# Moving the first early gate/up tile of the FFN into the attention chunk loop, with a new PSUM bank plan and weight-split schedule

A Trainium2 kernel in raw Bass, reviewed for correctness before it was run.

## The reference

~~~python
import numpy as np
import jax
import jax.numpy as jnp
def _softmax(x, axis=-1):
    return jax.nn.softmax(x, axis=axis)
def _gelu(x):
    return jax.nn.gelu(x, approximate=True)
def _silu(x):
    return jax.nn.silu(x)
def _sigmoid(x):
    return jax.nn.sigmoid(x)
def _layernorm(x, axis=-1, eps=1e-05):
    m = jnp.mean(x, axis=axis, keepdims=True)
    v = jnp.var(x, axis=axis, keepdims=True)
    return (x - m) / jnp.sqrt(v + eps)
def _scatter_add(tgt, idx, src, axis=0):
    return tgt.at[idx].add(src)
def _segment_sum(src, seg, n):
    return jax.ops.segment_sum(src, seg, n)
kernel_name = 'mk_seq_preln_d1_jaxref_r8_99ad74'
def setup_inputs(seed: int=0):
    np.random.seed(seed)
    _w = jnp.asarray
    def _L0_attn_setup():
        import jax, jax.numpy as jnp
        import numpy as np
        import math
        HIDDEN = 512
        NUM_HEADS = 32
        HEAD_DIM = HIDDEN // NUM_HEADS
        SCALE = 1.0 / HEAD_DIM
        def _alibi_slopes(n_heads: int) -> np.ndarray:
            cp2 = 2 ** math.floor(math.log2(n_heads))
            base = 2 ** (-2 ** (-(math.log2(cp2) - 3)))
            slopes = base ** np.arange(1, cp2 + 1, dtype=np.float32)
            if cp2 != n_heads:
                extra_base = 2 ** (-2 ** (-(math.log2(2 * cp2) - 3)))
                n_rem = min(cp2, n_heads - cp2)
                extra = extra_base ** np.arange(1, 1 + 2 * n_rem, 2, dtype=np.float32)
                slopes = np.concatenate([slopes, extra])
            return slopes.astype(np.float32)
        key = jax.random.key(seed)
        k1, k2, k3, k4, k5 = jax.random.split(key, 5)
        B, S = (2, 256)
        return {'hidden_states': jax.random.normal(k1, (B, S, HIDDEN), dtype=jnp.float32), 'w_attn': jax.random.normal(k2, (HIDDEN, 3 * HIDDEN), dtype=jnp.float32) * 0.02, 'b_attn': jnp.zeros((3 * HIDDEN,), dtype=jnp.float32), 'w_proj': jax.random.normal(k3, (HIDDEN, HIDDEN), dtype=jnp.float32) * 0.02, 'b_proj': jnp.zeros((HIDDEN,), dtype=jnp.float32)}
    _L0_attn_in = _L0_attn_setup()
    def _L0_ffn_setup():
        import jax, jax.numpy as jnp
        import numpy as np
        HIDDEN = 512
        INTER = 1376
        key = jax.random.key(seed)
        k0, k1, k2, k3 = jax.random.split(key, 4)
        scale_h = 1.0 / np.sqrt(HIDDEN)
        scale_i = 1.0 / np.sqrt(INTER)
        return {'x': jax.random.normal(k0, (4, 32, HIDDEN), dtype=jnp.float32), 'w_gate': jax.random.normal(k1, (INTER, HIDDEN), dtype=jnp.float32) * scale_h, 'w_up': jax.random.normal(k2, (INTER, HIDDEN), dtype=jnp.float32) * scale_h, 'w_down': jax.random.normal(k3, (HIDDEN, INTER), dtype=jnp.float32) * scale_i}
    _L0_ffn_in = _L0_ffn_setup()
    _d = {'L0_attn_hidden_states': _L0_attn_in['hidden_states'], 'L0_attn_w_attn': _L0_attn_in['w_attn'], 'L0_attn_b_attn': _L0_attn_in['b_attn'], 'L0_attn_w_proj': _L0_attn_in['w_proj'], 'L0_attn_b_proj': _L0_attn_in['b_proj'], 'L0_ffn_w_gate': _L0_ffn_in['w_gate'], 'L0_ffn_w_up': _L0_ffn_in['w_up'], 'L0_ffn_w_down': _L0_ffn_in['w_down']}
    _x0 = _d['L0_attn_hidden_states']
    _d['L0_attn_hidden_states'] = jax.random.normal(jax.random.fold_in(jax.random.key(seed), 1), (4, 512, 512), dtype=_x0.dtype)
    del _x0
    return _d
def reference(L0_attn_hidden_states, L0_attn_w_attn, L0_attn_b_attn, L0_attn_w_proj, L0_attn_b_proj, L0_ffn_w_gate, L0_ffn_w_up, L0_ffn_w_down):
    def _L0_attn_ref(hidden_states, w_attn, b_attn, w_proj, b_proj):
        import jax, jax.numpy as jnp
        import numpy as np
        import math
        HIDDEN = 512
        NUM_HEADS = 32
        HEAD_DIM = HIDDEN // NUM_HEADS
        SCALE = 1.0 / HEAD_DIM
        def _alibi_slopes(n_heads: int) -> np.ndarray:
            cp2 = 2 ** math.floor(math.log2(n_heads))
            base = 2 ** (-2 ** (-(math.log2(cp2) - 3)))
            slopes = base ** np.arange(1, cp2 + 1, dtype=np.float32)
            if cp2 != n_heads:
                extra_base = 2 ** (-2 ** (-(math.log2(2 * cp2) - 3)))
                n_rem = min(cp2, n_heads - cp2)
                extra = extra_base ** np.arange(1, 1 + 2 * n_rem, 2, dtype=np.float32)
                slopes = np.concatenate([slopes, extra])
            return slopes.astype(np.float32)
        B, S, _ = hidden_states.shape
        H, D = (NUM_HEADS, HEAD_DIM)
        qkv = hidden_states @ w_attn + b_attn
        q, k, v = jnp.split(qkv, 3, axis=-1)
        q = q.reshape(B, S, H, D)
        k = k.reshape(B, S, H, D)
        v = v.reshape(B, S, H, D)
        scores = jnp.einsum('bqhd,bkhd->bhqk', q, k) * SCALE
        slopes = jnp.asarray(_alibi_slopes(H))
        pos = jnp.arange(S)
        rel = pos[None, :] - pos[:, None]
        bias = slopes[:, None, None] * rel[None, :, :]
        causal = rel <= 0
        scores = jnp.where(causal[None, None], scores + bias[None], -jnp.inf)
        attn = jax.nn.softmax(scores, axis=-1)
        out = jnp.einsum('bhqk,bkhd->bqhd', attn, v).reshape(B, S, HIDDEN)
        return out @ w_proj + b_proj
    def _L0_ffn_ref(x, w_gate, w_up, w_down):
        import jax, jax.numpy as jnp
        import numpy as np
        HIDDEN = 512
        INTER = 1376
        gate = jax.nn.silu(jnp.einsum('bsh,ih->bsi', x, w_gate))
        up = jnp.einsum('bsh,ih->bsi', x, w_up)
        return jnp.einsum('bsi,hi->bsh', gate * up, w_down)
    x = L0_attn_hidden_states
    x = x + _L0_attn_ref(_layernorm(x, axis=-1), L0_attn_w_attn, L0_attn_b_attn, L0_attn_w_proj, L0_attn_b_proj)
    x = x + _L0_ffn_ref(_layernorm(x, axis=-1), L0_ffn_w_gate, L0_ffn_w_up, L0_ffn_w_down)
    return x
_drawn_inputs = setup_inputs
def setup_inputs(seed=0):
    import zlib
    import numpy as np
    out = dict(_drawn_inputs(seed))
    spreads = {'L0_attn_b_attn': (0.0, 0.1), 'L0_attn_b_proj': (0.0, 0.1)}
    factors = {}
    for name, (base, spread) in spreads.items():
        noise = np.random.default_rng([zlib.crc32(name.encode()), seed]).standard_normal(out[name].shape)
        drawn = base * np.exp(spread * noise) if base else spread * noise
        out[name] = jnp.asarray(drawn.astype(out[name].dtype))
    for name, factor in factors.items():
        out[name] = (out[name] * factor).astype(out[name].dtype)
    return out
~~~

## The kernel before

This version passed the check below.

Parts that the change does not touch are left out, as marked.

~~~python
from contextlib import ExitStack
import numpy as np
import concourse.bass as bass
from concourse import mybir
F32 = mybir.dt.float32
F32R = mybir.dt.float32r
BF16 = mybir.dt.bfloat16
ACT = mybir.ActivationFunctionType
ALU = mybir.AluOpType
AX = mybir.AxisListType
P = 128
B, S, D = 4, 512, 512
H, HD = 32, 16
F = 1376
KT = D // P
TT = S // P
HG = P // HD
G = H // HG
NQ = H // 4
QG = NQ // G
SLOTS = 4
FT = (F + P - 1) // P
EPS = 1e-5
NEG = -1e30
Q_TERM = (0, 1, 2, 0, 1, 0)
K_TERM = (0, 0, 0, 1, 1, 2)
TERMS = len(Q_TERM)
ROW_X = TERMS * HD
K_MAX = ROW_X + 1
K_SUM = ROW_X + 5
FINE = 32
N_FINE = S // FINE - 1
K_EXP = K_SUM + N_FINE
T_TILES, S_TILES = ((0,), (1, 3), (2,)), ((3,), (2,), (0, 1))
WIDE = (512, 512, 256)
COL0 = (0, 512, 1024)
NBLK = sum(WIDE) // P
PT_RING = 6
VH = HD + 1
HEADS, CHUNKS, GROUPS = B * H, B * NQ, B * G
AHEAD = 8
CB = CHUNKS // B
EARLY = 4
MADE = ((("V", 2, 0), ("V", 3, 0)), (("Q", 3, 0), ("K", 3, 0)), (("P", 0, -1), ("P", 1, -1)), (("P", 2, -1), ("P", 3, -1)),
        (("Q", 0, 1), ("K", 0, 1)), (("Q", 1, 1), ("K", 1, 1)), (("V", 0, 1), ("V", 1, 1)), (("Q", 2, 1), ("K", 2, 1)))
MADE_BANK = ((5, 7), (5, 7), (7, 5), (5, 7), (5, 7), (5, 7), (5, 7), (5, 7))
TOKENS_AT = {2: ((0, 5), (1, 5)), 3: ((2, 7), (3, 7))}
# ... lines 48 to 60 left out
SEQ = tile_sequence()
TILE_AT = {tile: n for n, (tile, _) in enumerate(SEQ)}
BY_ACT = "TQKV"
BY_DVE = "TQKP"
def act_reads(*tile):
    return sum(kind in BY_ACT for (kind, _, _), _ in SEQ[:TILE_AT[tile] + 1])
def dve_reads(*tile):
    return sum(kind in BY_DVE for (kind, _, _), _ in SEQ[:TILE_AT[tile] + 1])
def tiles_done(*tile):
# ... lines 70 to 103 left out
def moments(dve, stats, mv, moments_ready):
    for t in range(TT):
        last = dve.bn_aggr(mv[:, t, :], stats[:, t, :])
    last.then_inc(moments_ready, 1)
def normalise(dve, src, dst, mv, rstd, moments_ready, rstd_ready, count):
    dve.wait_ge(moments_ready, count)
    dve.wait_ge(rstd_ready, count)
    for t in range(TT):
        last = dve.tensor_scalar(dst[:, t, :], src[:, t, :], mv[:, t, 0:1], rstd[:, t:t + 1], ALU.subtract, ALU.mult)
    return last
def inverse_deviation(pool, mv, rstd, minus_half, moments_ready, var_ready, rstd_ready, count):
    pool.wait_ge(moments_ready, count)
# ... lines 116 to 126 left out
def kernel_body(nc, x_d, wqkv_d, bqkv_d, wproj_d, bproj_d, wgu_d, wd_d, qx_d, kx_d, out_d):
    with ExitStack() as whole:
        bank = [whole.enter_context(nc.psum_tensor(f"bank{i}", [P, 512], F32)) for i in range(8)]
        ident = whole.enter_context(nc.sbuf_tensor("ident", [P, P], F32))
        minus_half = whole.enter_context(nc.sbuf_tensor("minus_half", [P, TT], F32))
        fT_hi = whole.enter_context(nc.sbuf_tensor("fT_hi", [P, KT, S], F32R))
        fT_lo = whole.enter_context(nc.sbuf_tensor("fT_lo", [P, KT, S], F32R))
        xt = whole.enter_context(nc.sbuf_tensor("xt", [P, TT, D], F32))
        wgu_early = [xt[:, 2 * i:2 * i + 2, :].rearrange("p c (k m) -> p c k m", k=KT) for i in range(2)]
        w_hi = whole.enter_context(nc.sbuf_tensor("w_hi", [P, KT * 3 * D], F32R))
        w_lo = whole.enter_context(nc.sbuf_tensor("w_lo", [P, KT * 3 * D], F32R))
        n = EARLY * 2 * KT * P
        wgu_e_hi, wgu_e_lo = [w[:, 0:n].rearrange("p (f c k m) -> p f c k m", f=EARLY, c=2, k=KT) for w in (w_hi, w_lo)]
        gu_hi, gu_lo = [w[:, n:n + EARLY * S].rearrange("p (f s) -> p f s", f=EARLY) for w in (w_hi, w_lo)]
        early_in = [whole.enter_context(nc.semaphore(f"early_in{i}")) for i in range(2)]
        x1_stored = [whole.enter_context(nc.semaphore(f"x1_stored{i}")) for i in range(2)]
        tokens_dram = nc.dram_tensor("tokens_dram", [B, TT, P, D], F32, kind="Internal").ap()
        attention(nc, x_d, wqkv_d, bqkv_d, wproj_d, bproj_d, qx_d, kx_d, tokens_dram, bank, ident, minus_half, fT_hi, fT_lo,
                  xt, wgu_d, wgu_early, early_in, x1_stored, w_hi, w_lo, wgu_e_hi, wgu_e_lo, gu_hi, gu_lo)
        ffn(nc, tokens_dram, wgu_d, wd_d, out_d, bank, ident, minus_half, fT_hi, fT_lo, wgu_early, early_in,
            x1_stored, wgu_e_hi, wgu_e_lo, gu_hi, gu_lo, w_hi, w_lo)
def attention(nc, x_d, wqkv_d, bqkv_d, wproj_d, bproj_d, qx_d, kx_d, tokens_dram, bank, ident, minus_half, fT_hi, fT_lo,
              xt, wgu_d, wgu_early, early_in, x1_stored, w_hi, w_lo, wgu_e_hi, wgu_e_lo, gu_hi, gu_lo):
    x_v = x_d.rearrange("b (t p) d -> b t p d", p=P)
    stack_dram = nc.dram_tensor("stack_dram", [2, GROUPS, TERMS, P, S], BF16, kind="Internal").ap()
    slopes_dram = nc.dram_tensor("slopes_dram", [3, H, S], BF16, kind="Internal").ap()
    k_rows_dram = nc.dram_tensor("k_rows_dram", [K_EXP - ROW_X, S], BF16, kind="Internal").ap()
    q_rows_dram = nc.dram_tensor("q_rows_dram", [N_FINE, S], BF16, kind="Internal").ap()
    inv_dram = nc.dram_tensor("inv_dram", [GROUPS, HG, S], F32, kind="Internal").ap()
    pv_dram = nc.dram_tensor("pv_dram", [GROUPS, QG * P, S], F32, kind="Internal").ap()
    with ExitStack() as ctx:
        def sb(name, shape, dt=F32):
            return ctx.enter_context(nc.sbuf_tensor(name, shape, dt))
        def sem(name):
            return ctx.enter_context(nc.semaphore(name))
# ... lines 162 to 178 left out
        wgu_raw += wgu_early
        silu = scratch[:, 0:2 * S].rearrange("p (f s) -> p f s", f=2)
        gu = scratch[:, 2 * S:4 * S].rearrange("p (f s) -> p f s", f=2)
        q_st = sb("q_st", [P, SLOTS, 4, S], BF16)
        k_st = sb("k_st", [P, SLOTS, 4, S], BF16)
# ... lines 184 to 229 left out
        act_read = sem("act_read")
        dve_read = sem("dve_read")
        p2_done = sem("p2_done")
        p3_done = sem("p3_done")
# ... lines 234 to 249 left out
        inv_stored = sem("inv_stored")
        attn_in = sem("attn_in")
        attn_ready = sem("attn_ready")
        attn_hi = sem("attn_hi")
        attn_split = sem("attn_split")
        xr_biased = sem("xr_biased")
        raw_in = [sem(f"raw_in{f}") for f in range(EARLY)]
        early_hi_done = sem("early_hi_done")
        early_lo_done = sem("early_lo_done")
        gate_done = sem("early_gate_done")
        up_done = sem("early_up_done")
        silu_done = sem("early_silu_done")
        gu_done = sem("early_gu_done")
        gu_hi_done = sem("early_gu_hi_done")
        gu_lo_done = sem("early_gu_lo_done")
        GATE_BANK = (3, 5)
        block = ctx.enter_context(nc.Block())
        QU = 3 * 4
        STACK_INCS = 3 * 16
        HALVES = 2
        HS = S // HALVES
        PARTS_INCS = 3 * 16
        LAST = GROUPS - 1
        def sums_of(c):
            return c // 2 - 1 if c % 2 == 0 and c >= 2 else None
        def loaded_at(c):
            at = {1: (-1, 3), 3: (0, 0), 5: (0, 1), 7: (0, 2)}.get(c % CB)
            return group_of(c, at)
        def divided_at(c):
            at = {1: (-1, 3), 4: (0, 0), 6: (0, 1), 7: (0, 2)}.get(c % CB)
            return group_of(c, at)
# ... lines 281 to 317 left out
        def _(sp):
# ... lines 319 to 396 left out
            def store_tokens(b, t):
                sp.wait_ge(dve_read, dve_reads("P", b, t))
                sp.dma_start(tokens_dram[b, t], xr(b, t)).then_inc(x1_stored[t % 2], 16)
            store_parts("Q", 0, 0)
# ... lines 401 to 408 left out
            for c in range(CHUNKS):
# ... lines 410 to 445 left out
                if c == CHUNKS - 1:
                    for i in range(2):
                        sp.wait_ge(early_lo_done, 2 * (i + 3))
                        sp.dma_start(wgu_early[i], wgu_d[EARLY + i]).then_inc(early_in[i], 16)
                if cb == 5:
# ... lines 451 to 536 left out
        def _(act):
# ... lines 538 to 542 left out
            def transposed_hi(b, k):
                act.wait_ge(tile_done, tiles_done("T", b, k))
                act.copy(fT_hi[:, k, :], bank[tile_bank("T", b, k)][:, :]).then_inc(act_read, 1)
            def first_part(kind, b, g):
                c, n = "QK".index(kind), group_made(b, g)
# ... lines 548 to 551 left out
            def second_part(kind, b, g):
                c = "QK".index(kind)
                act.wait_ge(dve_read, dve_reads(kind, b, g))
                act.copy(part[:, c, 1, :], rest[:, :]).then_inc(p2_done, 1)
            def copy_values(b, t):
# ... lines 557 to 589 left out
                               bias=bias_qkv[:, 2 * G + g:2 * G + g + 1]).then_inc(attn_hi, 1)
            def place_maxima(c):
                n = 4 * TT
                act.wait_ge(m_copied, c + 1)
                for a in range(2):
                    row = ROW_X + 1 + 2 * a
                    act.dma_start(q_st[row:row + 1, c % SLOTS, :, :].rearrange("p h (t n) -> p (h t) n", n=P),
                                  mt[a * n:(a + 1) * n, c % 2, :]).then_inc(m_placed[c % 2], 16)
            def weight_hi(f, c):
                act.wait_ge(raw_in[f], 16)
                act.copy(wgu_e_hi[:, f, c, :, :], wgu_raw[f][:, c, :, :]).then_inc(early_hi_done, 1)
            def gate(f):
                act.wait_ge(gate_done, f + 1)
                act.wait_ge(early_lo_done, 2 * EARLY)
                need(act, gu_done, f - 1)
                act.activation(silu[:, f % 2, :], bank[GATE_BANK[f % 2]][:, :], ACT.Silu).then_inc(silu_done, 1)
            def high(f):
                act.wait_ge(gu_done, f + 1)
                act.copy(gu_hi[:, f, :], gu[:, f % 2, :]).then_inc(gu_hi_done, 1)
            for k in range(KT):
                if k == 2:
                    first_weights_hi(KT - 1)
                transposed_hi(0, k)
            act.wait_ge(wv_in, 16)
            act.copy(wqkv_hi[:, :, 2 * D:3 * D], wqkv_raw[:, :, 2 * D:3 * D]).then_inc(w_hi_done, 1)
            act.wait_ge(bias_in, 16)
            for kind in "QK":
                first_part(kind, 0, 0)
                second_part(kind, 0, 0)
            act.wait_ge(wproj_in, 16)
            act.copy(wproj_hi[:, :, :], wproj_raw[:, :, :]).then_inc(w_hi_done, 1)
# ... lines 621 to 628 left out
            for c in range(CHUNKS):
                for i in range(4):
# ... lines 631 to 641 left out
                        for tile in made(c - 1)[1:]:
                            if tile[0] == "K":
                                second_part(*tile)
                    if highs(c, i) is not None:
                        attention_hi(*highs(c, i))
                    exponential(h, 2)
                    if tokens_at(c, i) is not None:
                        transposed_hi(*tokens_at(c, i))
                    if i == 0 and c > 0:
                        copy_pv(c - 1)
                    if i == 1 and c + 1 < CHUNKS:
                        place_maxima(c + 1)
                    if i == 2:
                        for tile in made(c)[:1]:
                            read_tile(*tile)
                    if c in (CHUNKS - 4, CHUNKS - 3):
                        weight_hi(2 * (c - CHUNKS + 4) + i // 2, i % 2)
            attention_hi(*highs(CHUNKS, 0))
            copy_pv(CHUNKS - 1)
            gate(0)
            high(0)
            for i in range(HALVES):
                attention_hi(LAST, i)
            for f in range(1, EARLY):
                gate(f)
                high(f)
        @block.vector
        def _(dve):
            first_steps = [0]
            def first_step(ins):
                first_steps[0] += 1
                ins.then_inc(w_split_v, 1)
# ... lines 674 to 679 left out
            for t in range(TT):
                dve.wait_ge(x_in[t], 16)
                last = statistics(dve, xt, stats, t)
            first_step(last)
            moments(dve, stats, mv, moments_ready)
            dve.wait_ge(rows_in, 48)
# ... lines 686 to 693 left out
            def transposed_lo(b, k):
                dve.wait_ge(act_read, act_reads("T", b, k))
                dve.tensor_tensor(fT_lo[:, k, :], bank[tile_bank("T", b, k)][:, :], fT_hi[:, k, :].bitcast(F32),
                                  ALU.subtract).then_inc(dve_read, 1)
            def remainder(kind, b, g):
                c, n = "QK".index(kind), group_made(b, g)
                dve.wait_ge(act_read, act_reads(kind, b, g))
                need(dve, p3_done, 2 * n + c)
                dve.scalar_tensor_tensor(out=rest[:, :], in0=bank[tile_bank(kind, b, g)][:, :],
                                         scalar=bias_qkv[:, c * G + g:c * G + g + 1], in1=part[:, c, 0, :],
                                         op0=ALU.add, op1=ALU.subtract).then_inc(dve_read, 1)
            def add_projection(b, t):
                dve.wait_ge(tile_done, tiles_done("P", b, t))
                dve.wait_ge(xr_biased, b * TT + t + 1)
                dve.tensor_tensor(xr(b, t), bank[tile_bank("P", b, t)][:, :], xr(b, t), ALU.add).then_inc(dve_read, 1)
            def read_tile(kind, b, i):
                if kind in "QK":
# ... lines 711 to 713 left out
            def block_maxima(h, k):
# ... lines 715 to 720 left out
                for t in S_TILES[k]:
                    n = (t + 1) * P
                    last = dve.tensor_tensor_reduce(bank[k][:, at:at + n], bank[k][:, at:at + n], mask_qk[:, S - n:S], 1.0, NEG,
                                                    ALU.add, ALU.max, mx[:, h % 4, t:t + 1])
                    at += n
                last.then_inc(s_maxed, 1)
            def row_maxima(c):
                dve.wait_ge(s_maxed, QU * (c + 1))
# ... lines 729 to 754 left out
            def token_statistics(b, t):
                dve.wait_ge(x_in[t], (b + 1) * 16)
                last = statistics(dve, xt, stats, t)
                if t == TT - 1:
                    step(last)
                    moments(dve, stats, mv, moments_ready)
            def normalise_tokens(b, t):
                dve.wait_ge(moments_ready, b + 1)
                dve.wait_ge(rstd_ready, b + 1)
                dve.tensor_scalar(xt[:, t, :], xt[:, t, :], mv[:, t, 0:1], rstd[:, t:t + 1], ALU.subtract,
                                  ALU.mult).then_inc(normed, 1)
            def weight_lo(f, c):
                dve.wait_ge(early_hi_done, 2 * f + c + 1)
                dve.tensor_tensor(wgu_e_lo[:, f, c, :, :], wgu_raw[f][:, c, :, :], wgu_e_hi[:, f, c, :, :].bitcast(F32),
                                  ALU.subtract).then_inc(early_lo_done, 1)
            def gated(f):
                dve.wait_ge(silu_done, f + 1)
                dve.wait_ge(up_done, f + 1)
                need(dve, gu_hi_done, f - 1)
                dve.tensor_tensor(gu[:, f % 2, :], bank[GATE_BANK[f % 2] + 1][:, :], silu[:, f % 2, :],
                                  ALU.mult).then_inc(gu_done, 1)
                dve.wait_ge(gu_hi_done, f + 1)
                dve.tensor_tensor(gu_lo[:, f, :], gu[:, f % 2, :], gu_hi[:, f, :].bitcast(F32),
                                  ALU.subtract).then_inc(gu_lo_done, 1)
            for k in range(KT):
                if k % 2 == 0:
                    first_weights_lo(2 + k // 2)
                transposed_lo(0, k)
            assert first_steps[0] == qk_split_count()
            dve.wait_ge(bias_in, 16)
            dve.wait_ge(w_hi_done, KT + 1)
            first_step(dve.tensor_tensor(wqkv_lo[:, :, 2 * D:3 * D], wqkv_raw[:, :, 2 * D:3 * D],
                                         wqkv_hi[:, :, 2 * D:3 * D].bitcast(F32), ALU.subtract))
            assert first_steps[0] == v_split_count()
            remainder("Q", 0, 0)
# ... lines 790 to 802 left out
            for c in range(CHUNKS):
                for i in range(4):
# ... lines 805 to 830 left out
                    if i == 1:
                        for kind, b, t in made(c - 1)[1:]:
                            if (kind, t) == ("P", 3):
                                add_projection(b, t)
                    for a, half in lows(c, i):
                        attention_lo(a, half)
                    if tokens_at(c, i) is not None:
                        transposed_lo(*tokens_at(c, i))
                    if i == 3 and c + 2 < CHUNKS:
                        row_maxima(c + 2)
                    if statistics_at(c) is not None:
                        for t in ((0,), (1, 2), (3,), ())[i]:
                            token_statistics(statistics_at(c), t)
                    if normalised_at(c) is not None:
                        normalise_tokens(normalised_at(c), i)
                    if c in (CHUNKS - 3, CHUNKS - 2):
                        weight_lo(2 * (c - CHUNKS + 3) + i // 2, i % 2)
            for i in range(HALVES):
                for a, half in lows(CHUNKS, i):
                    attention_lo(a, half)
            gated(0)
            invert_sums(0)
            step(invert_sums(1))
            divide(LAST, 0)
            invert_sums(2)
            attention_lo(LAST, 0)
            step(invert_sums(3))
            divide(LAST, 1)
            attention_lo(LAST, 1)
            gated(1)
            gated(2)
            for t in range(TT):
# ... lines 863 to 865 left out
        def _(pe):
            pe.wait_ge(masks_made, 3)
            def free(*tile):
                before = before_in_bank(*tile)
                if before is not None:
                    if before[0] in BY_ACT:
                        pe.wait_ge(act_read, act_reads(*before))
                    if before[0] in BY_DVE:
                        pe.wait_ge(dve_read, dve_reads(*before))
                return bank[tile_bank(*tile)]
            def transpose_tokens(b, k):
                pe.wait_ge(normed, TT * b + 1)
                out = free("T", b, k)
                for t in range(TT):
                    last = pe.transpose(out[:, t * P:(t + 1) * P], xt[:, t, k * P:(k + 1) * P], ident[:, :])
                last.then_inc(tile_done, 1)
            def project(kind, b, i, lo=0, hi=3 * KT):
                out = free(kind, b, i) if lo == 0 else bank[tile_bank(kind, b, i)]
                first = (kind, b, i) == ("Q", 0, 0)
                if lo == 0 and kind in "QKV" and not first:
                    pe.wait_ge(dve_read, dve_reads("T", b, KT - 1))
                if lo == 0 and (kind, b) == ("P", B - 1):
                    pe.wait_ge(s_maxed, 3 * HEADS)
                for p in range(lo, hi):
                    k, n = p // 3, p % 3
                    if kind == "P":
# ... lines 892 to 894 left out
                        a, w = ((aT_hi, wproj_hi), (aT_hi, wproj_lo), (aT_lo, wproj_hi))[n]
                        last = pe.matmul(out[:, :], a[:, k, at], w[:, k, :], start=(p == 0), stop=(p == 3 * KT - 1))
                    elif kind == "V":
                        at = slice(i * P, (i + 1) * P)
                        a, w = ((fT_hi, wqkv_hi), (fT_hi, wqkv_lo), (fT_lo, wqkv_hi))[n]
                        last = pe.matmul(out[:, :], a[:, k, at], w[:, k, 2 * D:3 * D], start=(p == 0),
                                         stop=(p == 3 * KT - 1))
                    else:
                        at = "QK".index(kind) * D + i * P
                        w, a = ((wqkv_hi, fT_hi), (wqkv_hi, fT_lo), (wqkv_lo, fT_hi))[n]
                        if first and n == 0:
                            pe.wait_ge(dve_read, dve_reads("T", b, k))
                        if first and n == 2 and k < 2:
                            pe.wait_ge(w_split, k + 1)
                        if first and n == 2 and k >= 2:
                            pe.wait_ge(w_split_v, k)
                        last = pe.matmul(out[:, :], w[:, k, at:at + P], a[:, k, :], start=(p == 0),
                                         stop=(p == 3 * KT - 1))
                if hi == 3 * KT:
                    last.then_inc(tile_done, 1)
            def between(c, lo, hi):
                tiles = made(c)
                if c >= CHUNKS - 2:
                    k = c - (CHUNKS - 2)
                    for p in range(lo, min(hi, 3 * TT)):
                        project("P", B - 1, p // 3, 3 * k + p % 3, 3 * k + p % 3 + 1)
                elif tiles:
                    if lo < 3 * KT:
                        project(*tiles[0], lo, min(hi, 3 * KT))
                    if hi > 3 * KT:
                        project(*tiles[1], max(lo - 3 * KT, 0), hi - 3 * KT)
            def scores(h, k):
                if h >= HEADS:
                    return
                c, s = h // 4, h // 4 % SLOTS
                if h == 0 and k == 0:
                    pe.wait_ge(k_rows_in, 32)
                    pe.wait_ge(dve_read, dve_reads("T", 0, KT - 1))
                if h % 4 == 0 and k == 0:
                    pe.wait_ge(stacked[s], (c // SLOTS + 1) * STACK_INCS)
                need(pe, s_maxed, 3 * h + k - 2)
                at = 0
                for t in S_TILES[k]:
                    n = (t + 1) * P
                    last = pe.matmul(bank[k][:, at:at + n], q_st[0:K_MAX, s, h % 4, t * P:(t + 1) * P],
                                     k_st[0:K_MAX, s, h % 4, 0:n], start=True, stop=True)
                    at += n
                last.then_inc(s_done, 1)
            def transpose_maxima(c):
                need(pe, pv_copied, c - 1)
# ... lines 945 to 947 left out
            def shifted_scores(h, k):
# ... lines 949 to 955 left out
                for t in T_TILES[k][::-1]:
                    n = S - t * P
                    at = S - P if t == 3 else 0
                    last = pe.matmul(bank[3 + u % 2][:, at:at + n], k_st[0:K_EXP, s, h % 4, t * P:(t + 1) * P],
                                     q_st[0:K_EXP, s, h % 4, t * P:S], start=True, stop=True)
                last.then_inc(t_done, 1)
            def weigh_values(c, tiles):
                b = c // CB
                for t in tiles:
                    if t == 0:
                        pe.wait_ge(masked, 8 * c + 7)
                        pe.wait_ge(act_read, act_reads("V", b, TT - 1))
                        pe.wait_ge(m_copied, min(c + 2, CHUNKS))
                    if t == 1:
                        pe.wait_ge(masked, 8 * c + 8)
                    at = (0, 4 * P, 8 * P, 7 * P)[t]
                    n = S - t * P
                    for j in range(4):
                        v = ((b % 2 * TT + t) * H + (4 * c + j) % H) * VH
                        last = pe.matmul(bank[6][32 * j:32 * j + 32, t * P:S], v_all[:, v:v + 2 * HD],
                                         pt[:, (4 * c + j) % PT_RING, at:at + n], start=(t == 0), stop=(t == 2))
                    if t == 2:
                        last.then_inc(pv_done, 1)
            for k in range(KT):
                transpose_tokens(0, k)
            project("Q", 0, 0)
            project("K", 0, 0)
            pe.wait_ge(w_split_v, v_split_count())
            project("V", 0, 0)
            project("V", 0, 1)
            project("Q", 0, 1)
            project("K", 0, 1)
            for h in range(AHEAD):
                for k in range(3):
                    scores(h, k)
                    at = 9 * (h % 4) // 3 + k
                    project("QK"[h // 4], 0, 2, at, at + 1)
                if h == 5:
                    transpose_maxima(0)
            for c in range(CHUNKS):
                for i in range(4):
                    h = 4 * c + i
                    for k in range(3):
                        scores(h + AHEAD, k)
                        if (i, k) == (1, 1) and c + 1 < CHUNKS:
                            transpose_maxima(c + 1)
                        if (i, k) == (1, 2) and tokens_at(c, 1) is not None:
                            transpose_tokens(*tokens_at(c, 1))
                        shifted_scores(h, k)
                        if i > 0 and k < 2:
                            between(c, 8 * (i - 1) + 4 * k, 8 * (i - 1) + 4 * k + 4)
                        if (i, k) == (0, 1) and c > 0:
                            weigh_values(c - 1, (0, 1, 3, 2))
                        if (i, k) == (0, 1) and tokens_at(c, 0) is not None:
                            transpose_tokens(*tokens_at(c, 0))
            def gate_up(f):
                if f == 0:
                    pe.wait_ge(early_lo_done, 2 * EARLY)
                    pe.wait_ge(dve_read, dve_reads("T", B, KT - 1))
                    pe.wait_ge(exp_done, 3 * HEADS)
                if f == 1:
                    pe.wait_ge(dve_read, dve_reads("P", B - 2, TT - 1))
                    pe.wait_ge(pv_copied, CHUNKS)
                need(pe, gu_done, f - 1)
                for c, done in enumerate((gate_done, up_done)):
                    exact_product(pe, bank[GATE_BANK[f % 2] + c],
                                  [(wgu_e_hi[:, f, c, k, :], wgu_e_lo[:, f, c, k, :], fT_hi[:, k, :], fT_lo[:, k, :])
                                   for k in range(KT)]).then_inc(done, 1)
            def project_block(k):
                for t in range(TT):
                    project("P", B - 1, t, 3 * k, 3 * k + 3)
            weigh_values(CHUNKS - 1, (0, 1, 3, 2))
            gate_up(0)
            project_block(2)
            gate_up(1)
            gate_up(2)
            project_block(3)
            gate_up(3)
def qk_split_count():
    return 1 + KT - 2
def v_split_count():
    return qk_split_count() + 1
def exact_product(pe, out, operands, start=True, stop=True):
    passes = [p for a_hi, a_lo, b_hi, b_lo in operands for p in ((a_hi, b_hi), (a_hi, b_lo), (a_lo, b_hi))]
    for i, (a, c) in enumerate(passes):
        last = pe.matmul(out[:, :], a, c, start=(start and i == 0), stop=(stop and i == len(passes) - 1))
    return last
def ffn(nc, tokens_dram, wgu_d, wd_d, out_d, bank, ident, minus_half, hT_hi, hT_lo, wgu_early, early_in, x1_stored,
        wgu_e_hi, wgu_e_lo, gu_hi, gu_lo, w_hi, w_lo):
    out_v = out_d.rearrange("b (t p) d -> b t p d", p=P)
    RAW, RAW_DOWN, GU, WD = 2, 3, EARLY, 4
    PLAIN = EARLY + 1
    TILES = [(0, EARLY)] + [(1, f) for f in range(PLAIN)]
    UNITS = [(0, f) for f in range(PLAIN, FT)] + [(1, f) for f in range(FT)]
    FIRST = FT - PLAIN
    DOWNS = [(0, f) for f in range(FT - 1)] + [(1, 0), (0, FT - 1)] + [(1, f) for f in range(1, FT)]
    DOWNS += [(b + 2, f) for b, f in DOWNS]
    PAIR = 2 * FT
    BEHIND = {u: EARLY + u for u in range(FIRST)} | {u: PAIR + u - FIRST - 1 for u in range(FIRST + 1, len(UNITS))}
    END = {FIRST - 1: FT, len(UNITS) - 1: PAIR + FT}
    DOWN_BANK = ((0, 1, 2, 3), (7, 6, 4, 5), (4, 5, 6, 7), (2, 1, 3, 0))
    T_BANK = (6, 7, 4, 5)
# ... lines 1058 to 1066 left out
    with ExitStack() as ctx:
        def sb(name, shape, dt=F32):
            return ctx.enter_context(nc.sbuf_tensor(name, shape, dt))
        def sem(name):
            return ctx.enter_context(nc.semaphore(name))
        plain_hi = sb("plain_hi", [P, 2, KT, P], F32R)
        plain_lo = sb("plain_lo", [P, 2, KT, P], F32R)
        def tile_weights(f, c, k):
            return (wgu_e_hi[:, f, c, k, :], wgu_e_lo[:, f, c, k, :]) if f < EARLY else (plain_hi[:, c, k, :], plain_lo[:, c, k, :])
        def place(w, u):
            at = u % 2 * 2 * 2 * KT * P
# ... lines 1078 to 1133 left out
        summed = sem("summed")
        silu_done = sem("silu_done")
        even_done = sem("even_done")
        odd_done = sem("odd_done")
# ... lines 1138 to 1245 left out
        def _(act):
# ... lines 1247 to 1260 left out
            def tile_gate(i):
                b, f = TILES[i]
                act.wait_ge(tile_done, 2 * i + 1)
                if i >= 2:
                    act.wait_ge(odd_done, i - 2) if i > 2 else act.wait_ge(even_done, 1)
                act.activation(gates[:, i % 2, :], bank[4 + 2 * (i % 2)][:, :], ACT.Silu).then_inc(silu_done, 1)
            def weights_hi(u):
                if u >= len(UNITS):
# ... lines 1269 to 1273 left out
                act.wait_ge(raw_in[(u + 1) % RAW], 16 * ((u + 1) // RAW + 1))
                raw, hi = wgu_raw[(u + 1) % RAW], place(w_hi, u)
                act.copy(hi[:, A11:A12 + 1, :, :].rearrange("p o k m -> p (o k) m"), raw[:, 0, :, :])
                act.copy(hi[:, A22, :, :], raw[:, 1, 2:4, :]).then_inc(w_hi_done, 1)
            def weight_sums_hi(u):
                if u >= len(UNITS):
# ... lines 1280 to 1320 left out
            for u in range(len(UNITS)):
# ... lines 1322 to 1325 left out
                act.wait_ge(summed, 7 * u + 1)
                act.activation(gates[:, 0, :], gates[:, 0, :], ACT.Silu).then_inc(silu_done, 1)
                weights_hi(u + 1)
                if u in BEHIND:
# ... lines 1330 to 1336 left out
                act.wait_ge(summed, 7 * u + 6)
                act.activation(gates[:, 1, :], gates[:, 1, :], ACT.Silu).then_inc(silu_done, 1)
                product_hi(DOWNS.index((2 * pair, f)))
                if u in END:
# ... lines 1341 to 1348 left out
        def _(dve):
# ... lines 1350 to 1357 left out
            def tile_product(i):
                b, f = TILES[i]
                dve.wait_ge(silu_done, i + 1)
                dve.wait_ge(tile_done, 2 * i + 2)
                dst, done = (gu_even[:, :], even_done) if b == 0 else (gu_odd[:, f, :], odd_done)
# ... lines 1363 to 1368 left out
            def combine_first(i):
                if i == 0:
                    dve.wait_ge(t_hi, 2 * KT)
                    dve.tensor_tensor(cT[T1], oT[0], hT_hi[:, 0:2, :].bitcast(F32), ALU.subtract).then_inc(combined, 1)
                elif i == 1:
                    dve.wait_ge(combined, 1)
                    dve.tensor_tensor(cT[T1], cT[T1], hT_lo[:, 0:2, :].bitcast(F32), ALU.subtract).then_inc(combined, 1)
                elif i == 2:
                    dve.tensor_tensor(cT[T3], oT[1], oT[0], ALU.subtract).then_inc(combined, 1)
                elif i == 3:
                    dve.wait_ge(combined, 2)
                    dve.tensor_tensor(cT[T2], oT[1], cT[T1], ALU.subtract).then_inc(combined, 1)
# ... lines 1381 to 1405 left out
            def weights_lo(u):
# ... lines 1407 to 1410 left out
                dve.tensor_tensor(lo[:, A11:A12 + 1, :, :].rearrange("p o k m -> p (o k) m"), raw[:, 0, :, :],
                                  hi[:, A11:A12 + 1, :, :].rearrange("p o k m -> p (o k) m"), ALU.subtract)
                dve.tensor_tensor(lo[:, A22, :, :], raw[:, 1, 2:4, :], hi[:, A22, :, :], ALU.subtract).then_inc(w_lo_done, 1)
            def weight_sums_lo(u):
                if u >= len(UNITS):
# ... lines 1416 to 1418 left out
                dve.tensor_tensor(lo[:, S1:S4 + 1, :, :], weight_sum[:, :, :, :], hi[:, S1:S4 + 1, :, :],
                                  ALU.subtract).then_inc(w_lo_done, 1)
            def transposed_lo(dst, hi, source, count):
                dve.wait_ge(t_hi, count)
                dve.tensor_tensor(dst, source[:, :], hi.bitcast(F32), ALU.subtract).then_inc(t_lo, 1)
            def round_lo(r):
                count = 2 * KT + 5 * r
# ... lines 1426 to 1456 left out
            for u in range(len(UNITS)):
# ... lines 1458 to 1481 left out
                if u in END:
                    product_lo(END[u] - 1)
                dve.wait_ge(silu_done, len(TILES) + 2 * u + 2)
                dve.tensor_tensor(gu_odd[:, f, :], gates[:, 1, :], up_odd, ALU.mult).then_inc(odd_done, 1)
                dve.wait_ge(product_done, 7 * u + P4 + 1)
# ... lines 1487 to 1507 left out
        def _(pe):
# ... lines 1509 to 1523 left out
            def transpose(dst, b, k):
                for t in range(TT):
                    last = pe.transpose(dst[:, t * P:(t + 1) * P], hn[b % 2][:, t, k * P:(k + 1) * P], ident[:, :])
                last.then_inc(t_done, 1)
            def transpose_round(r):
                pe.wait_ge(normed, 3)
# ... lines 1530 to 1544 left out
            def down(n, t):
# ... lines 1546 to 1556 left out
                if f == FT - 1:
                    last.then_inc(sum_done, 1)
                    if t == TT - 1:
                        pe.wait_ge(sum_done, (b + 1) * TT)
                        pe.sem_inc(down_done, 1)
                elif t == TT - 1:
                    last.then_inc(down_done, 1)
            def block_product(u, j, o, x_hi, x_lo):
                w, v = place(w_hi, u), place(w_lo, u)
# ... lines 1566 to 1624 left out
def kernel(**inputs):
# ... lines 1626 to 1645 left out
    args = [nc.dram_tensor(n, a.shape, mybir.dt.from_np(a.dtype), kind="ExternalInput").ap() for n, a in arrays.items()]
    out = nc.dram_tensor("out", (B, S, D), F32, kind="ExternalOutput").ap()
# ... lines 1648 to 1650 left out
~~~

## The change

The last attention chunks leave the TensorEngine's "between" slots empty while ScalarE is still busy with exponentials. This version fills chunk `CHUNKS - 3` with the 24 passes of the gate and up products of FFN tile 0, placed in banks 5 and 7, which the token tiles and every projection tile but the last no longer need. The hi and lo splits of weights 0 and 1 move one chunk earlier so that the operands are ready. Only the last projection tile, which shares a bank with the up product, is started later; the remaining early tiles rotate through banks 3, 4, 5 and 6.

~~~diff
--- before.py
+++ after.py
@@ -261,9 +261,9 @@
         silu_done = sem("early_silu_done")
         gu_done = sem("early_gu_done")
         gu_hi_done = sem("early_gu_hi_done")
         gu_lo_done = sem("early_gu_lo_done")
-        GATE_BANK = (3, 5)
+        GATE_BANK, UP_BANK = (5, 3, 5, 3), (7, 4, 6, 4)
         block = ctx.enter_context(nc.Block())
         QU = 3 * 4
         STACK_INCS = 3 * 16
         HALVES = 2
@@ -601,9 +601,9 @@
             def gate(f):
                 act.wait_ge(gate_done, f + 1)
                 act.wait_ge(early_lo_done, 2 * EARLY)
                 need(act, gu_done, f - 1)
-                act.activation(silu[:, f % 2, :], bank[GATE_BANK[f % 2]][:, :], ACT.Silu).then_inc(silu_done, 1)
+                act.activation(silu[:, f % 2, :], bank[GATE_BANK[f]][:, :], ACT.Silu).then_inc(silu_done, 1)
             def high(f):
                 act.wait_ge(gu_done, f + 1)
                 act.copy(gu_hi[:, f, :], gu[:, f % 2, :]).then_inc(gu_hi_done, 1)
             for k in range(KT):
@@ -653,10 +653,10 @@
                         place_maxima(c + 1)
                     if i == 2:
                         for tile in made(c)[:1]:
                             read_tile(*tile)
-                    if c in (CHUNKS - 4, CHUNKS - 3):
-                        weight_hi(2 * (c - CHUNKS + 4) + i // 2, i % 2)
+                    if c in (CHUNKS - 5, CHUNKS - 3):
+                        weight_hi(c - CHUNKS + 5 + i // 2, i % 2)
             attention_hi(*highs(CHUNKS, 0))
             copy_pv(CHUNKS - 1)
             gate(0)
             high(0)
@@ -770,9 +770,9 @@
             def gated(f):
                 dve.wait_ge(silu_done, f + 1)
                 dve.wait_ge(up_done, f + 1)
                 need(dve, gu_hi_done, f - 1)
-                dve.tensor_tensor(gu[:, f % 2, :], bank[GATE_BANK[f % 2] + 1][:, :], silu[:, f % 2, :],
+                dve.tensor_tensor(gu[:, f % 2, :], bank[UP_BANK[f]][:, :], silu[:, f % 2, :],
                                   ALU.mult).then_inc(gu_done, 1)
                 dve.wait_ge(gu_hi_done, f + 1)
                 dve.tensor_tensor(gu_lo[:, f, :], gu[:, f % 2, :], gu_hi[:, f, :].bitcast(F32),
                                   ALU.subtract).then_inc(gu_lo_done, 1)
@@ -842,10 +842,10 @@
                         for t in ((0,), (1, 2), (3,), ())[i]:
                             token_statistics(statistics_at(c), t)
                     if normalised_at(c) is not None:
                         normalise_tokens(normalised_at(c), i)
-                    if c in (CHUNKS - 3, CHUNKS - 2):
-                        weight_lo(2 * (c - CHUNKS + 3) + i // 2, i % 2)
+                    if c in (CHUNKS - 4, CHUNKS - 2):
+                        weight_lo(c - CHUNKS + 4 + i // 2, i % 2)
             for i in range(HALVES):
                 for a, half in lows(CHUNKS, i):
                     attention_lo(a, half)
             gated(0)
@@ -911,13 +911,28 @@
                         last = pe.matmul(out[:, :], w[:, k, at:at + P], a[:, k, :], start=(p == 0),
                                          stop=(p == 3 * KT - 1))
                 if hi == 3 * KT:
                     last.then_inc(tile_done, 1)
+            def first_gate_up(lo, hi):
+                if lo == 0:
+                    pe.wait_ge(early_lo_done, 2)
+                    pe.wait_ge(dve_read, max(dve_reads("T", B, KT - 1), dve_reads("P", B - 2, TT - 1)))
+                for p in range(lo, hi):
+                    c, k, n = p // (3 * KT), p % (3 * KT) // 3, p % 3
+                    w, a = ((wgu_e_hi, fT_hi), (wgu_e_hi, fT_lo), (wgu_e_lo, fT_hi))[n]
+                    last = pe.matmul(bank[(GATE_BANK, UP_BANK)[c][0]][:, :], w[:, 0, c, k, :], a[:, k, :],
+                                     start=(p % (3 * KT) == 0), stop=(p % (3 * KT) == 3 * KT - 1))
+                    if p == 3 * KT - 1:
+                        last.then_inc(gate_done, 1)
+                    if p == 6 * KT - 1:
+                        last.then_inc(up_done, 1)
             def between(c, lo, hi):
                 tiles = made(c)
-                if c >= CHUNKS - 2:
+                if c == CHUNKS - 3:
+                    first_gate_up(lo, hi)
+                elif c >= CHUNKS - 2:
                     k = c - (CHUNKS - 2)
-                    for p in range(lo, min(hi, 3 * TT)):
+                    for p in range(lo, min(hi, 3 * (TT - 1))):
                         project("P", B - 1, p // 3, 3 * k + p % 3, 3 * k + p % 3 + 1)
                 elif tiles:
                     if lo < 3 * KT:
                         project(*tiles[0], lo, min(hi, 3 * KT))
@@ -1008,27 +1023,27 @@
                             weigh_values(c - 1, (0, 1, 3, 2))
                         if (i, k) == (0, 1) and tokens_at(c, 0) is not None:
                             transpose_tokens(*tokens_at(c, 0))
             def gate_up(f):
-                if f == 0:
+                if f == 1:
                     pe.wait_ge(early_lo_done, 2 * EARLY)
-                    pe.wait_ge(dve_read, dve_reads("T", B, KT - 1))
                     pe.wait_ge(exp_done, 3 * HEADS)
-                if f == 1:
-                    pe.wait_ge(dve_read, dve_reads("P", B - 2, TT - 1))
+                if f == 2:
                     pe.wait_ge(pv_copied, CHUNKS)
                 need(pe, gu_done, f - 1)
                 for c, done in enumerate((gate_done, up_done)):
-                    exact_product(pe, bank[GATE_BANK[f % 2] + c],
+                    exact_product(pe, bank[(GATE_BANK, UP_BANK)[c][f]],
                                   [(wgu_e_hi[:, f, c, k, :], wgu_e_lo[:, f, c, k, :], fT_hi[:, k, :], fT_lo[:, k, :])
                                    for k in range(KT)]).then_inc(done, 1)
             def project_block(k):
                 for t in range(TT):
+                    if (k, t) == (2, TT - 1):
+                        pe.wait_ge(gu_done, 1)
+                        project("P", B - 1, t, 0, 3 * k)
                     project("P", B - 1, t, 3 * k, 3 * k + 3)
             weigh_values(CHUNKS - 1, (0, 1, 3, 2))
-            gate_up(0)
+            gate_up(1)
             project_block(2)
-            gate_up(1)
             gate_up(2)
             project_block(3)
             gate_up(3)
 def qk_split_count():
~~~

## The check

The check is the build for the chip, then a run in the instruction-level simulator with its race detector on. The run must end, and the outputs must be finite and agree with the reference within bounds. The ways it can end:

A. it passes
B. a data race: two accesses to the same memory (SBUF, PSUM or DRAM) that nothing orders, a PSUM bank conflict among them
C. a semaphore race: a wait that different increments can meet, or an increment or clear that is not ordered with a wait and can change what the wait sees
D. deadlock or hang: instructions wait on each other for ever, whether the build finds the cycle, the simulator stops, or the run times out
E. NaN or inf turns up in an output or on the way
F. wrong values: finite, but they differ from the reference by more than the check allows
G. a read of memory that was never written or still holds another tile's data, or an access out of bounds
H. the build refuses the kernel: no space, an operand or instruction that the hardware rules do not allow, or a check of the builder such as low-precision accumulation
I. the chip stops the program with an error

## The review, before the run

Numbers used: `CHUNKS` = 32, `CB` = 8, `TT` = `KT` = `EARLY` = 4. The new work sits in chunk 29.

**Pass counts.** `between` is called with lo = 0, 4, …, 20, so `first_gate_up` runs p = 0..23. Gate is p 0..11 and up is p 12..23. `start` falls on 0 and 12, `stop` on 11 and 23. `gate_done` rises at p = 11 and `up_done` at p = 23, once each. The operand order equals `exact_product`. `gate_up(1..3)` adds three more, so the `f + 1` waits still match.

**Banks 5 and 7 at chunk 29.** Their last tiles are P(2,2) in 5 and P(2,3) in 7, both from chunk 27. T(4,0..1) in 5 and T(4,2..3) in 7 came earlier. The wait `max(dve_reads("T", B, KT - 1), dve_reads("P", B - 2, TT - 1))` covers all of them and the writes of `fT_hi` and `fT_lo`. ACT's reads of T are ordered through `transposed_lo`, which waits on `act_read`. Chunks 28 to 31 make no Q/K/V tiles, because those would belong to batch 4.

**Bank reuse in the tail.**
- f=1 takes 3/4, the shifted-score banks, after `exp_done` 384.
- f=2 takes 5/6: `need(pe, gu_done, 1)` covers bank 5, and `pv_copied` 32 covers bank 6.
- f=3 takes 3/4 after `gu_done` 2. DVE's product waits on `silu_done`, so ACT's read is covered too.
- P(3,3) must be in bank 7: the old plan held 3 to 6 for gate/up and the other three P tiles fit 0 to 2. It starts after `pe.wait_ge(gu_done, 1)`, so the up product has been read.

**P(3,*) passes.** Chunks 30 and 31 now cover p 0..8, which is t = 0..2 with k = 0 and 1. `project_block(2)` gives t=3 passes 0..5 and then 6..8, and `project_block(3)` gives 9..11. Every tile gets 12 passes, one start and one stop. `tile_done` still rises in t order.

**Weight splits.** ACT at 27 gives f = 0, 0, 1, 1 and at 29 gives 2, 2, 3, 3. DVE does the same at 28 and 30. The sequence is unchanged, so `2 * f + c + 1` and SP's waits for 6 and 8 keep their meaning. `early_lo_done` ≥ 2 is exactly f=0. PE reads columns 0..1023 of `w_hi`/`w_lo` while f=2,3 write from 2048 up, so they are disjoint.

**Overwriting wqkv.** `wgu_e_hi` lies over the QKV weights. Their last reader is K(3,3) at chunk 25. ACT's `second_part` for it, at chunk 26, waits on the DVE read that follows that matmul. The write at chunk 27 is therefore ordered, and DVE's write at 28 is ordered by its own `remainder`.

**Deadlock.** PE at chunk 29 i=1 needs DVE chunk 28 i=1, which needs the other engines' chunk 28 at most. In the tail, `gu_done` ≥ 1 needs ACT `gate(0)`, after `copy_pv(31)`. That needs `weigh_values(31)`, which PE issues before. The attention halves before `gated(0)` are group 14 and need no later PE work. No cycle appears.

**`silu` and `gu`.** `gate` still waits for `early_lo_done` 8, and the two-deep waits are unchanged.

**Least trusted place.** `act.wait_ge(raw_in[f], 16)` now runs in chunk 27 for f = 0 and 1, and the SP code that loads those buffers is not shown and did not move. If SP issued the loads only after `copy_pv(27)`, in chunk 28, ACT would block for ever. If SP waits on `copy_pv(26)`, ACT has already done it. If it waits on T(4,3), PE can reach that with ACT stopped at `weight_hi(0, 0)`: the exponentials of head 108 and the hi copy of T(4,2) precede it, and T(4,3) is issued before the third shifted score of head 109. The old use at the start of chunk 28 suggests loads at 27 or earlier.

Numerics are unchanged: the same products in the same order.

Chances: A 0.79, B 0.06, C 0.01, D 0.08, E 0.01, F 0.02, G 0.02, H 0.01, I 0.00.

Forecast: A.

## The result

The version passed the check. It also gave the right result on a Trainium2 chip.

## Which parts matter

Each of these was run through the same check:

- the change without its part at lines 605 to 658 (from `act.activation(silu[:, f % 2, :], bank[GATE_BANK[f % 2]][:, :], ACT.Si`) of the kernel before: passed the check
- the change without its part at lines 1012 to 1017 (from `if f == 0:`) of the kernel before: passed the check

## Why

The move is safe because every new use of a bank or weight slice that the printed lines show is ordered by a wait after the last earlier user, and the counts fit. `CHUNKS` is 32, so `first_gate_up` fills the slots of chunk 29.

**Gate and up of tile 0, banks 5 and 7.** The six `between` calls cover p = 0..23. `start` falls on 0 and 12 and `stop` on 11 and 23, and each `done` rises once. The wait `max(dve_reads("T", B, KT - 1), dve_reads("P", B - 2, TT - 1))` covers the last T and P tiles, hence both banks and `fT_hi`/`fT_lo`. The P term names that order directly. `early_lo_done` ≥ 2 implies it for P(2,3) as well, since DVE's `weight_lo(0, 1)` stands after its `add_projection` of that tile in chunk 28.

**P(3,3).** The deferral in `project_block` points to bank 7, which holds the up product; `tile_bank` itself is left out. `min(hi, 3 * (TT - 1))` keeps this tile out of chunks 30 and 31, and `pe.wait_ge(gu_done, 1)` holds it until DVE has read the product. With the old bound, 3 * TT, its first pass would have overwritten the product while `gated(0)` still had to read it. Passes 0..5, 6..8 and 9..11 still make twelve.

**Bank names on three engines.** PE, ACT and DVE all index by `f`. The first partial run puts `GATE_BANK[f % 2]` back on ACT. The values (5, 3, 5, 3) repeat with period two, so the banks are the same. `UP_BANK` is (7, 4, 6, 4): the same slip on DVE would read bank 7 instead of 6 for f = 2 (not run).

**Later tiles.** `need(pe, gu_done, f - 1)` orders f = 2 after the read of bank 5 and f = 3 after the reads of 3 and 4. `gu_done` also covers ACT's read, since DVE waits for `silu_done` first.

**Weight split.** The first partial run also moves `weight_hi(0..1)` back to chunk 28. DVE's splits of f = 0 and 1 are in its chunk 28 and wait for `early_hi_done`; PE waits for `early_lo_done` ≥ 2 in chunk 29. The version passed, so the earlier ACT slot is a matter of schedule, not of correctness.

**The conditions in `gate_up`.** The second partial run restores the old tests while only f = 1..3 are called. The `f == 0` branch then never runs, so PE loses its waits for `early_lo_done` 8 and `exp_done`. The old `f == 1` branch still waits for `pv_copied` ≥ 32, and ACT issues `copy_pv(31)` after its last exponential. That covers banks 3, 4 and 6 at once.

For the weights in that run, `gu_done` ≥ 1 comes from `gated(0)`, which DVE issues after all eight `weight_lo`; this covers f = 2 and 3. For f = 1, DVE splits in chunk 28, before `row_maxima(31)` in chunk 29. `weigh_values(31)` waits for `m_copied` 32. The link from `row_maxima` to `m_copied` passes through left-out lines.

**Not settled.** No run removed the waits of `first_gate_up`, the deferral of P(3,3) or DVE's `UP_BANK[f]`, so what the deferral and `UP_BANK[f]` prevent is argued from the code, and the `dve_read` wait may be redundant beside the one for `early_lo_done`. The SP lines that load the raw weights are left out. The passes show that ACT's waits at chunk 27 and at chunk 28 are both met, not by which line. No timing is shown, so nothing says whether the move saves time.

## On a chip

The chip run gave the right result, so no wrong order showed in that run. The Trainium skill's page "PSUM — Partial Sum Buffer" says that two engines on one bank and quadrant at once are not arbitrated on hardware, so bank safety rests on the semaphore waits. A simulator pass alone also leaves open whether the chip's own engine timings favour the new schedule; no timing is shown.

## The review in hindsight

The forecast was right. The deciding step was the bank history: for 5 and 7 it found the last tiles and the wait that covers both, and for P(3,3) it tied bank 7 to `pe.wait_ge(gu_done, 1)`. Counting the passes of each P(3,t) tile across the chunk loop and `project_block` closed the other likely fault.

Two remarks remain. The place named as least trusted, `act.wait_ge(raw_in[f], 16)` in chunk 27, was left on "The old use at the start of chunk 28 suggests loads at 27 or earlier". That is an inference about SP lines that are left out, and the passing run is what closes it. The first partial run shows that chunk 28 works as well.

The review also listed `exp_done` 384 as the order for banks 3 and 4 in the tail, which is correct for this version. It did not notice that a wait for `pv_copied` 32 at f = 1 would imply the same order, because `copy_pv(31)` stands after every exponential in ACT's code. The second partial run, which waits in that way, passed.

## What to carry to other kernels

When a product moves earlier into banks that other tiles use, list for each bank the tile before it and the tile after it, and find a wait for both ends. Here the tile after, P(3,3), had to move too. When a table of banks replaces a modulo, check each engine's index against the table's period: `f % 2` on `GATE_BANK` changed nothing because its values repeat. A removed wait does not prove a race: first look for another wait on an increment that the same engine issues later, as `pv_copied` stood in for `exp_done`. Check also that the two instructions complete in that order, which two DMAs of one queue need not do.
